# A change to a kernel

A Trainium2 kernel in raw Bass. Each change is traced through the code before it is run; then its result is given, and at the end why.

## The inputs

The reference program's inputs, by name, type and shape:

~~~text
x: float32 [32, 256, 256]
ctx_1024: float32 [32, 256, 256]
L0_xattn_Wq: float32 [256, 256]
L0_xattn_Wk: float32 [256, 256]
L0_xattn_Wv: float32 [256, 256]
L1_xattn_norm1_w: float32 [256]
L1_xattn_norm1_b: float32 [256]
L1_xattn_norm2_w: float32 [256]
L1_xattn_norm2_b: float32 [256]
L1_xattn_norm3_w: float32 [256]
L1_xattn_norm3_b: float32 [256]
L1_xattn_gamma1: float32 [256]
L1_xattn_gamma2: float32 [256]
L1_xattn_fc1_w: float32 [4, 256]
L1_xattn_fc1_b: float32 [4]
L1_xattn_fc2_w: float32 [256, 4]
L1_xattn_fc2_b: float32 [256]
~~~

## The kernel

This version passes the check below. Parts that the changes do not touch are left out, as marked.

~~~python
from contextlib import ExitStack
import concourse.bass as bass
from concourse import mybir
F32 = mybir.dt.float32
BF16 = mybir.dt.bfloat16
I32 = mybir.dt.int32
ALU = mybir.AluOpType
ACT = mybir.ActivationFunctionType
AX = mybir.AxisListType
P = 128
B = 32
N = 256
D = 256
NT = N // P
DC = D // P
TILES = B * NT
NH = 16
DK = D // NH
H = 4
U = H + 2
EPS = 1e-5
VW = 32
SCALE1 = float(D) ** -0.5
RSQRT_SEED = float(0x5F3759DF)
NEWTON = 3
SLOTS = 8
TBANK = (3, 4, 2)
GROUP = TILES // 2
LATE = {20: (0,), 22: (1,), 23: (2,), 24: (3,), 25: (4,), 26: (5,), 27: (6,), 28: (7,), 29: (8,)}
NEXT = {0: (0,), 2: (3,), 3: (4,), 5: (7,), 7: (8,)}
SBANK1 = (0, 1, 5)
SLOTS_L = ((0, 1, 3), (3, 1, 2), (5, 1, 1))
SLOTS_R = ((0, 3, 2), (1, 3, 2), (2, 1, 1))
QUADS = B // 4
SLOT = 64
SU = 6 * U
CO = 2 * H + 2
SC = 6 * CO
HP = [(8 * o + 2 * i + e, 8 * o + 2 * i + e + 2) for o in range(2) for e in range(2) for i in (0, 2)]
NHP = len(HP)
COLS = {}
_n = 0
for _name, _w in (("w1", 2), ("b1", 2), ("w2", 2), ("b2", 2), ("w3", 2), ("b3", 2), ("g1", 2), ("g2", 2),
                  ("even", 1), ("odd", 1), ("fc1b", H), ("a5", DC * (H + 1)), ("fc1", DC * H)):
    COLS[_name] = (_n, _n + _w)
    _n += _w
NPAR = _n
def build(nc, x, ctx, x0t, c0t, wqt, wkt, wvt, params, out):
    stack = ExitStack()
    def sb(name, shape, dt=F32):
        return stack.enter_context(nc.sbuf_tensor(name, shape, dt))
    def sem(name):
        return stack.enter_context(nc.semaphore(name))
    psum = stack.enter_context(nc.psum_tensor("psum", [P, 8 * 512], F32))
    bank = [psum[:, 512 * i:512 * (i + 1)] for i in range(8)]
    def tiles(ap, w=256):
        return ap[:, 0:2 * w].rearrange("p (a b) -> p a b", a=2)
# ... lines 58 to 78 left out
    XT = sb("XT", [P, 4, DC, 2 * N])
    Fall = sb("Fall", [P, B, DC, N])
    nmax = sb("nmax", [P, 2, NT])
    E = sb("E", [P, 2, NT * N])
    PT = sb("PT", [P, 8, NT * N])
# ... lines 84 to 86 left out
    OA = sb("OA", [P, QUADS, NT, 4, H + 1])
    a5c = sb("a5c", [P, DC, H + 1])
    MT = sb("MT", [P, DC, U])
    prodQ = sb("prodQ", [P, DC, (H + 1) ** 2])
    prodK = sb("prodK", [P, DC, U * U])
    Q = sb("Q", [P, (H + 1) ** 2])
    K = sb("K", [P, U * U])
# ... lines 94 to 100 left out
    u = sb("u", [P, TILES, U])
    uK = sb("uK", [P, TILES, U])
    w1s, b1s = sb("w1s", [P, DC]), sb("b1s", [P, DC])
    fc1s = sb("fc1s", [P, DC, H])
    g12 = sb("g12", [P, DC])
    cut = sb("cut", [P, TILES, CO])
# ... lines 107 to 113 left out
    RT = sb("RT", [P, DC * P], BF16)
# ... lines 115 to 117 left out
    PT2 = PT[:, :, :].rearrange("p (a m) n -> p a m n", m=2)
    big = kv
    o2T = wqT
    rB = sb("rB", [P, TILES])
    cT = sb("cT", [P, 2, 2 * NT * P], BF16)
    oT = XT[:, 3, :, :]
    def c_(name, i=None, w=None):
        a, b = COLS[name]
        return par[:, a:b] if i is None else par[:, a + i:a + i + 1]
    par_in, q_in, k_in, v_in = sem("par_in"), sem("q_in"), sem("k_in"), sem("v_in")
    consts = sem("consts")
# ... lines 129 to 143 left out
    oq_mm, oTq_ok, ob_mm, o_saved = sem("oq_mm"), sem("oTq_ok"), sem("ob_mm"), sem("o_saved")
    alg = sem("alg")
    mean_mm, qk_mm, gelu_ok = sem("mean_mm"), sem("qk_mm"), sem("gelu_ok")
    r_mm, rt_ok, zero_ok = sem("r_mm"), sem("rt_ok"), sem("zero_ok")
# ... lines 148 to 151 left out
    o2T_ok, back_mm = sem("o2T_ok"), sem("back_mm")
    ct_mm, cT_ok, f_mm, fin_ok = sem("ct_mm"), sem("cT_ok"), sem("f_mm"), sem("fin_ok")
    summed_ok = sem("summed_ok")
    h_ok, co_ok, sC_ok, pads_ok = sem("h_ok"), sem("co_ok"), sem("sC_ok"), sem("pads_ok")
    out_done = sem("out_done")
# ... lines 157 to 159 left out
    PAIRS = B // 2
    EARLY = 3
    LEAD = 1
    def halves(v):
        return v.rearrange("p (t d) -> p t d", t=NT)
    def stat(pair, side, m, t, k):
        return bn[:, pair % 4, side, m, 3 * t + k:3 * t + k + 1]
    def root_of(pair, side, m, t):
        return rstd[:, pair % 4, side, NT * m + t:NT * m + t + 1]
    ALG = {}
    def slots(to, w, place):
        a, step, n = place
        return to[:, :, 0:6 * w].rearrange("p t (s k) -> p t s k", k=w)[:, :, a:a + step * (n - 1) + 1:step, :]
    def repeated(v, n):
        return v.unsqueeze(2).to_broadcast([P, v.shape[1], n, v.shape[2]])
    def EH(n):
        return E[:, n, :] if n < 2 else PT[:, 4 + n, :]
    SBANK = ((bank[3], bank[4]), (bank[2], bank[7]))
    def scored(p):
        return psum[:, 1024 * (1 - p % 2):1024 * (2 - p % 2)]
    def score_bank(p, m):
        return bank[2 * (1 - p % 2) + m]
    STORED = tuple(range(PAIRS))
    def result(n):
        return {13: (2, 3), 15: (0, 1)}.get(n, (6, 7))
    def results(n):
        a, _ = result(n)
        return psum[:, 512 * a:512 * (a + 2)]
    def pair(n):
        return Fall[:, 2 * n:2 * n + 2, :, :].rearrange("p b c n -> p (b c n)")
    TURNS = [(p, 0) for p in range(EARLY)] + [(p, 1) for p in range(EARLY)] \
        + [(p, side) for p in range(EARLY, PAIRS) for side in range(2)]
    def turns_to(p, side):
        return 2 * TURNS.index((p, side)) + 2
    def members(g):
        return slice(GROUP * g, GROUP * (g + 1))
    def quarter(h):
        return slice(GROUP + GROUP // 2 * h, GROUP + GROUP // 2 * (h + 1))
    def couple(v, q, t, half):
        first = 8 * q + 4 * t + 2 * half
        return v[:, first:first + 2, :].rearrange("p m r -> p (m r)")
    block = stack.enter_context(nc.Block())
    @block.sync
    def _(sp):
        sp.dma_start(par[:, :], params).then_inc(par_in, 16)
        for dst, src, arrived in ((x0T, x0t, q_in), (wqT, wqt, q_in), (c0T, c0t, k_in), (wkT, wkt, k_in),
                                  (wvT, wvt, v_in)):
            sp.dma_start(dst[:, :, :], src).then_inc(arrived, 16)
        for p in range(PAIRS):
            if p >= SLOTS // 2:
                sp.wait_ge(t_mm, turns_to(p - SLOTS // 2, 1))
            for src, dst, arrived in ((c_d, cN, c_in), (x_d, xN, x_in)):
                for b in (2 * p, 2 * p + 1):
                    sp.dma_start(dst[:, b % SLOTS, :], src[b, :, :]).then_inc(arrived[b % SLOTS], 16)
        for n, b in ((n, b) for n in STORED for b in (2 * n, 2 * n + 1)):
            sp.wait_ge(fin_ok, n + 1 + (b == B - 1))
            sp.dma_start(out_d[b, :, :], Fall[:, b, :, :].rearrange("p c n -> p (c n)")).then_inc(out_done, 16)
        sp.wait_ge(out_done, 16 * B)
    @block.vector
    def _(dve):
        count = [0]
        def link(ins, name=None):
            ins.then_inc(alg, 1)
            count[0] += 1
            dve.wait_ge(alg, count[0])
            if name:
                ALG[name] = count[0]
        def left_cut(v, left, to, w):
            link(dve.tensor_copy(slots(to, w, SLOTS_L[0]), repeated(v, 3)))
            link(dve.tensor_tensor(left, v, to[:, :, 0:w], ALU.subtract))
        def left_rest(left, to, w):
            link(dve.tensor_copy(slots(to, w, SLOTS_L[1]), repeated(left, 2)))
            link(dve.tensor_tensor(to[:, :, 5 * w:6 * w], left, to[:, :, 3 * w:4 * w], ALU.subtract))
        def left_cuts(v, left, to, w):
            left_cut(v, left, to, w)
            left_rest(left, to, w)
        def right_cuts(v, left, to, w):
            link(dve.tensor_copy(slots(to, w, SLOTS_R[0]), repeated(v, 2)))
            link(dve.tensor_copy(to[:, :, 5 * w:6 * w], v))
            link(dve.tensor_tensor(left, v, to[:, :, 0:w], ALU.subtract))
            link(dve.tensor_copy(slots(to, w, SLOTS_R[1]), repeated(left, 2)))
            link(dve.tensor_tensor(to[:, :, 2 * w:3 * w], left, to[:, :, w:2 * w], ALU.subtract))
# ... lines 242 to 244 left out
        a5 = c_("a5").rearrange("p (c k) -> p c k", c=DC)
        link(dve.tensor_scalar(w1s[:, :], c_("w1"), SCALE1, None, ALU.mult))
        link(dve.tensor_scalar(b1s[:, :], c_("b1"), SCALE1, None, ALU.mult))
        link(dve.tensor_scalar(fc1s[:, :, :], c_("fc1").rearrange("p (c k) -> p c k", c=DC), 1.0 / SCALE1, None,
                               ALU.mult), "scaled")
        dve.wait_ge(mean_mm, 1)
        link(dve.tensor_tensor(a5c[:, :, :], a5, bank[6][:, 0:H + 1].unsqueeze(1).to_broadcast([P, DC, H + 1]),
                               ALU.subtract))
        for c in range(DC):
            link(dve.tensor_scalar(MT[:, c, 0:H + 1], a5c[:, c, :], c_("w3", c), None, ALU.mult))
            link(dve.tensor_copy(MT[:, c, U - 1:U], c_("b3", c)))
        for dst, src, n in ((prodQ, a5c, H + 1), (prodK, MT, U)):
            for c in range(DC):
                link(dve.tensor_tensor(dst[:, c, :].rearrange("p (i j) -> p i j", i=n),
                                       src[:, c, :].unsqueeze(2).to_broadcast([P, n, n]),
                                       src[:, c, :].unsqueeze(1).to_broadcast([P, n, n]), ALU.mult), "prods")
        def output_operand(part):
            if part == 0:
                link(dve.tensor_tensor(g12[:, :], c_("g1"), c_("g2"), ALU.mult))
                for c in range(DC):
                    link(dve.tensor_scalar(Rt[:, c, 0:H], a5[:, c, 0:H], c_("g2", c), None, ALU.mult))
                    link(dve.tensor_scalar(Rt[:, c, H:CO], MT[:, c, :], g12[:, c:c + 1], None, ALU.mult))
                    link(dve.scalar_tensor_tensor(Rt[:, c, CO - 1:CO], a5[:, c, H:H + 1], c_("g2", c),
                                                  Rt[:, c, CO - 1:CO], ALU.mult, ALU.add))
                dve.wait_ge(zero_ok, 4)
            else:
                left_cuts(Rt[:, :, :], Rcut[:, :, :], stR[:, :, part - 1, :], CO)
                ALG["stR"] = count[0]
        output_operand(0)
        dve.wait_ge(k_mm, 1)
        for e, m in enumerate(("even", "odd")):
            dve.tensor_scalar(kTm[:, e, :, :], tiles(bank[1]), c_(m), None, ALU.mult).then_inc(kT_ok, 1)
        dve.wait_ge(qk_mm, 1)
        link(dve.tensor_copy(Q[:, :], bank[5][:, 0:(H + 1) ** 2]))
# ... lines 279 to 281 left out
        def statistics(b, side):
            src, arrived = ((cN, c_in), (xN, None))[side]
            if side == 0:
                dve.wait_ge(c_in[b % SLOTS], 16 * (b // SLOTS + 1))
            elif b < 4:
                dve.wait_ge(y_first, b + 1)
            else:
                dve.wait_ge(y_ok, b - 3)
            dve.bn_stats(bn[:, (b // 2) % 4, side, b % 2, :],
                         src[:, b % SLOTS, :].rearrange("p (t d) -> p d t", t=NT)).then_inc(st_ok, 1)
            stats[0] += 1
        def variances(p):
            sides = slice(1, 2) if p < EARLY else slice(0, 2)
            dve.wait_ge(st_ok, stats[0])
            if p >= EARLY:
                dve.tensor_scalar(nmean[:, p % 4, :].rearrange("p (m t) -> p m t", t=NT),
                                  bn[:, p % 4, 0, :, :].rearrange("p m (t k) -> p m t k", t=NT)[:, :, :, 1],
                                  -1.0, None, ALU.mult).then_inc(nmean_ok, 1)
            dve.tensor_scalar(vps[:, p % 4, sides, :].rearrange("p s (m t) -> p s m t", t=NT),
                              bn[:, p % 4, sides, :, :].rearrange("p s m (t k) -> p s m t k", t=NT)[:, :, :, :, 2],
                              1.0 / D, EPS, ALU.mult, ALU.add).then_inc(vps_ok, 1)
        def normal(b):
            p, m = b // 2, b % 2
            dve.wait_ge(root_ok, p + 1)
            for t in range(NT):
                own = xN[:, b % SLOTS, t * D:(t + 1) * D]
                dve.tensor_scalar(own, own, stat(p, 1, m, t, 1), root_of(p, 1, m, t), ALU.subtract, ALU.mult)\
                    .then_inc(zy_ok, 1)
        for p in range(NHP + 1):
            if p < NHP:
# ... lines 312 to 314 left out
                for m in range(2):
                    dve.tensor_reduce(hmax[:, 2 * (p % 2) + m, :], tiles(SBANK[p % 2][m]), AX.X, ALU.max, negate=True)\
                        .then_inc(max0_ok, 1)
            if p >= 1:
# ... lines 319 to 322 left out
            if p < NHP:
                if p < 2 * EARLY:
                    statistics(p, 0)
                elif p == 2 * EARLY:
                    dve.wait_ge(st_ok, 2 * EARLY)
                    dve.tensor_scalar(nmean[:, 0:EARLY, :].rearrange("p q (m t) -> p q m t", t=NT),
                                      bn[:, 0:EARLY, 0, :, :].rearrange("p q m (t k) -> p q m t k", t=NT)[:, :, :, :, 1],
                                      -1.0, None, ALU.mult).then_inc(vps_first, 1)
                    dve.tensor_scalar(vps[:, 0:EARLY, 0, :].rearrange("p q (m t) -> p q m t", t=NT),
                                      bn[:, 0:EARLY, 0, :, :].rearrange("p q m (t k) -> p q m t k", t=NT)[:, :, :, :, 2],
                                      1.0 / D, EPS, ALU.mult, ALU.add).then_inc(vps_first, 1)
        dve.wait_ge(o0_mm, NHP // 2)
        dve.tensor_copy(oT[:, 1, :], bank[1][:, :]).then_inc(oT_ok[1], 1)
        dve.wait_ge(ot_mm, 1)
        for t in range(NT):
            o = bank[5 + t][:, :].rearrange("p (h k) -> p h k", h=NH)
            dve.reciprocal(hsum[:, t, :].unsqueeze(2), o[:, :, DK:DK + 1]).then_inc(hsum_ok, 1)
        for t in range(NT):
            o = bank[5 + t][:, :].rearrange("p (o e j k) -> p o e j k", o=2, e=2, j=4)
            to = tgt2[:, t, :].rearrange("p (o j e k) -> p o e j k", o=2, j=4, e=2)
            by = hsum[:, t, :].rearrange("p (o e j) -> p o e j", o=2, e=2)
            dve.wait_ge(hsum_ok, t + 1)
            for half in range(2):
                dve.tensor_tensor(to[:, half], o[:, half, :, :, 0:DK],
                                  by[:, half].unsqueeze(3).to_broadcast([P, 2, 4, DK]), ALU.mult).then_inc(tgt2_ok, 1)
        def spread(ap, w):
            return ap.unsqueeze(2).to_broadcast([P, ap.shape[1], w])
        def produced(n):
            return big[:, 0:GROUP * n * n].rearrange("p (t j i) -> p t j i", t=GROUP, j=n)
        def products(v, m, n):
            link(dve.tensor_tensor(produced(n), v.unsqueeze(2).to_broadcast([P, GROUP, n, n]),
                                   m.rearrange("p (j i) -> p j i", j=n).unsqueeze(1).to_broadcast([P, GROUP, n, n]),
                                   ALU.mult))
        def newton(v, y, t):
            link(dve.tensor_tensor(t, y, y, ALU.mult))
            link(dve.scalar_tensor_tensor(t, t, -0.5, v, ALU.mult, ALU.mult))
            link(dve.scalar_tensor_tensor(y, t, 1.5, y, ALU.add, ALU.mult))
        def second_left(h):
            G = quarter(h)
            dve.wait_ge(summed_ok, 4 + 4 * (h + 1))
            left_cuts(uK[:, G, :], cut[:, G, 0:U], sU[:, 0, G, :], U)
            ALG["left", 1 + h] = count[0]
        def algebra(g, part):
            G = members(g)
            oa = OA[:, :, :, :, :].rearrange("p q t i k -> p (q t i) k")[:, G, :]
            w5, v, y, t = W5[:, G, :], var[:, G], r3[:, G], t3[:, G]
            if part == 0:
                dve.wait_ge(o_saved, QUADS // 2 * (g + 1))
                link(dve.reciprocal(rA[:, G].unsqueeze(2), oa[:, :, H:H + 1]))
                link(dve.tensor_tensor(hpre[:, G, :], oa[:, :, 0:H], spread(rA[:, G], H), ALU.mult))
                link(dve.tensor_tensor(hpre[:, G, :], hpre[:, G, :], c_("fc1b").unsqueeze(1).to_broadcast([P, GROUP, H]),
                                       ALU.add), ("hpre", g))
            elif part == 1:
                dve.wait_ge(gelu_ok, g + 1)
                dve.wait_ge(zero_ok, 6)
                products(ha[:, G, :], Q[:, :], H + 1)
            elif part == 2:
                link(dve.tensor_reduce(w5, produced(H + 1), AX.X, ALU.add))
            elif part == 3:
                if g == 1:
                    dve.wait_ge(summed_ok, 4)
                link(dve.tensor_tensor(w5, w5, ha[:, G, :], ALU.mult))
                link(dve.tensor_reduce(v, w5, AX.X, ALU.add))
                link(dve.tensor_scalar(v, v, EPS, None, ALU.add))
                link(dve.tensor_scalar(y.bitcast(I32), v.bitcast(I32), 1, None, ALU.logical_shift_right))
                link(dve.tensor_scalar(y.bitcast(I32), y.bitcast(I32), -1.0, RSQRT_SEED, ALU.mult, ALU.add))
                newton(v, y, t)
            elif part == 4:
                newton(v, y, t)
                newton(v, y, t)
                link(dve.tensor_tensor(u[:, G, 0:H + 1], ha[:, G, :], spread(y, H + 1), ALU.mult), ("u", g))
            elif part == 5:
                products(u[:, G, :], K[:, :], U)
            elif part == 6:
                link(dve.tensor_reduce(uK[:, G, :], produced(U), AX.X, ALU.add))
            elif part == 7:
                left_cut(uK[:, G, :], cut[:, G, 0:U], sU[:, 0, G, :], U)
            else:
                left_rest(cut[:, G, 0:U], sU[:, 0, G, :], U)
                ALG["left", g] = count[0]
        def add(b):
            dve.wait_ge(tgt2_ok, 2 * NT)
            dve.wait_ge(x_in[b], 16)
            dve.tensor_tensor(xN[:, b, :], xN[:, b, :], tgt2[:, :, :].rearrange("p t d -> p (t d)"), ALU.add)\
                .then_inc(y_first, 1)
        add(0)
        add(1)
        statistics(0, 1)
        statistics(1, 1)
        variances(0)
        add(2)
        add(3)
        normal(0)
        normal(1)
# ... lines 417 to 424 left out
        def maximum(b):
            dve.wait_ge(s_mm, b + 1)
            if b >= 2:
                dve.wait_ge(exp_ok, 2 * b - 2)
            dve.tensor_reduce(nmax[:, b % 2, :], tiles(bank[SBANK1[b % 3]]), AX.X, ALU.max, negate=True)\
                .then_inc(max_ok, 1)
        def by_batch(v, w):
            return v.rearrange("p (t i k) -> p t i k", t=NT, i=4)[:, :, :, 0:w]
        def values(q):
            dve.wait_ge(vb_mm, q + 1)
            if q >= 2:
                dve.wait_ge(oq_mm, q - 1)
            dve.tensor_copy(V1[:, q % 2, :, :, 0:H], by_batch(bank[6][:, 0:N], H)).then_inc(V1_ok, 1)
        def saved(q):
            dve.wait_ge(ob_mm, q + 1)
            dve.tensor_copy(OA[:, q, :, :, :], by_batch(bank[7][:, 0:N], H + 1)).then_inc(o_saved, 1)
        for b in range(B):
            k, m, q = b // 2, b % 2, b // 4
            if k + 3 < PAIRS:
                statistics(b + 6, 0)
                statistics(b + 6, 1)
# ... lines 446 to 448 left out
            if b % 4 == 2:
                values(q)
            if b % 4 == 3 and q >= 1:
                saved(q - 1)
            if k + 2 < PAIRS:
                normal(b + 4)
            if b == 18:
                output_operand(2)
            for part in LATE.get(b, ()):
                algebra(0, part)
        def maxima(p):
            dve.wait_ge(s2_mm, p + 1)
            if p >= 2:
                dve.wait_ge(m_mm, p - 1)
            dve.tensor_reduce(nm2[:, p % 2, :, 0:NT], scored(p).rearrange("p (m t k) -> p m t k", m=2, t=NT), AX.X,
                              ALU.max, negate=True).then_inc(max2_ok, 1)
        def collected(q):
            dve.wait_ge(o2_mm, q + 1)
            if q >= 2:
                dve.wait_ge(back_mm, q - 1)
            dve.tensor_copy(o2T[:, q % 2, :], bank[5][:, 0:N]).then_inc(o2T_ok, 1)
        def returned(q):
            own = slice(8 * q, 8 * (q + 1))
            dve.wait_ge(back_mm, q + 1)
            o = bank[5][:, 0:NT * P].rearrange("p (t k) -> p t k", k=VW)
            dve.reciprocal(rB[:, own].unsqueeze(2), o[:, :, U - 1:U]).then_inc(h_ok, 1)
            dve.wait_ge(h_ok, q + 1)
            dve.tensor_tensor(co[:, own, H:CO - 1], o[:, :, 0:H + 1], spread(rB[:, own], H + 1), ALU.mult)\
                .then_inc(co_ok, 1)
        def finish(n):
            dve.wait_ge(f_mm, n + 1)
            if n < PAIRS - 1:
                dve.tensor_tensor(pair(n), results(n), pair(n), ALU.add).then_inc(fin_ok, 1)
            else:
                for m in range(2):
                    own = Fall[:, 2 * n + m, :, :].rearrange("p c n -> p (c n)")
                    dve.tensor_tensor(own, bank[result(n)[m]], own, ALU.add).then_inc(fin_ok, 1)
        maxima(0)
        saved(QUADS - 1)
        for p in range(2 * QUADS + 5):
            if p + 1 < PAIRS:
                maxima(p + 1)
            if p % 2 == 0 and 2 <= p < 2 * QUADS + 2:
                collected((p - 2) // 2)
            if p % 2 == 1 and 3 <= p < 2 * QUADS + 1:
                returned((p - 3) // 2)
            if p == 2 * QUADS:
                returned(QUADS - 1)
            if p >= 5:
                finish(p - 5)
            for part in NEXT.get(p, ()):
                if part < 7:
                    algebra(1, part)
                else:
                    second_left(part - 7)
    @block.gpsimd
    def _(pool):
# ... lines 506 to 529 left out
        pool.memset(sC[:, :, SC:SLOT], 0.0).then_inc(zero_ok, 1)
        def add(b):
            pool.wait_ge(x_in[b % SLOTS], 16 * (b // SLOTS + 1))
            if b == 4:
                pool.wait_ge(tgt2_ok, 2 * NT)
                pool.wait_ge(zy_ok, 4)
            pool.tensor_tensor(xN[:, b % SLOTS, :], xN[:, b % SLOTS, :], tgt2[:, :, :].rearrange("p t d -> p (t d)"),
                               ALU.add).then_inc(y_ok, 1)
        def root(p):
            sides = slice(1, 2) if p < EARLY else slice(0, 2)
            n = 2 * NT * (1 if p < EARLY else 2)
            pool.wait_ge(vps_ok, p + 1)
            pool.tensor_tensor(rstd[:, p % 4, sides, :].rearrange("p s k -> p (s k)"),
                               vps[:, p % 4, sides, :].rearrange("p s k -> p (s k)"), minus_half[:, 0:n], ALU.pow)\
                .then_inc(root_ok, 1)
        def normal(b):
            p, m = b // 2, b % 2
            if p < EARLY:
                pool.wait_ge(root_first, 1)
            else:
                pool.wait_ge(nmean_ok, p - EARLY + 1)
                pool.wait_ge(root_ok, p + 1)
            for t in range(NT):
                own = cN[:, b % SLOTS, t * D:(t + 1) * D]
                pool.tensor_scalar(own, own, nmean[:, p % 4, NT * m + t:NT * m + t + 1], root_of(p, 0, m, t), ALU.add,
                                   ALU.mult)\
                    .then_inc(zc_ok, 1)
        pool.wait_ge(consts, 13)
# ... lines 558 to 563 left out
        root(0)
        add(4)
        root(1)
        add(5)
        for b in range(B):
            k, m = b // 2, b % 2
            if k + 3 < PAIRS:
                add(b + 6)
            if m == 0 and k + 2 < PAIRS:
                root(k + 2)
            if EARLY <= k + 2 < PAIRS:
                normal(b + 4)
        sums = [0]
        def summed(ins):
            ins.then_inc(summed_ok, 1)
            sums[0] += 1
            pool.wait_ge(summed_ok, sums[0])
        def produced(n, T):
            return big[:, 0:T * n * n].rearrange("p (t j i) -> p t j i", t=T, j=n)
        def products(v, m, n, T):
            summed(pool.tensor_tensor(produced(n, T), v.unsqueeze(2).to_broadcast([P, T, n, n]),
                                      m.rearrange("p (j i) -> p j i", j=n).unsqueeze(1).to_broadcast([P, T, n, n]),
                                      ALU.mult))
        def weights5():
            G = members(1)
            pool.wait_ge(gelu_ok, 2)
            pool.wait_ge(alg, ALG["left", 0])
            products(ha[:, G, :], Q[:, :], H + 1, GROUP)
            q = produced(H + 1, GROUP)
            summed(pool.tensor_tensor(q[:, :, :, 0:2], q[:, :, :, 0:2], q[:, :, :, 2:4], ALU.add))
            summed(pool.tensor_tensor(q[:, :, :, 0:1], q[:, :, :, 0:1], q[:, :, :, 1:2], ALU.add))
            summed(pool.tensor_tensor(W5[:, G, :].unsqueeze(3), q[:, :, :, 0:1], q[:, :, :, 4:5], ALU.add))
        def keyed(h):
            G = quarter(h)
            if h == 0:
                pool.wait_ge(alg, ALG["u", 1])
            products(u[:, G, :], K[:, :], U, GROUP // 2)
            q = produced(U, GROUP // 2)
            summed(pool.tensor_tensor(q[:, :, :, 0:3], q[:, :, :, 0:3], q[:, :, :, 3:6], ALU.add))
            summed(pool.tensor_tensor(q[:, :, :, 0:1], q[:, :, :, 0:1], q[:, :, :, 1:2], ALU.add))
            summed(pool.tensor_tensor(uK[:, G, :].unsqueeze(3), q[:, :, :, 0:1], q[:, :, :, 2:3], ALU.add))
        def right(g):
            G = members(0) if g == 0 else quarter(g - 1)
            to, own, left = sU[:, 1, G, :], u[:, G, :], cutR[:, G, :]
            pool.wait_ge(alg, ALG["u", min(g, 1)])
            pool.wait_ge(zero_ok, 6)
            pool.tensor_copy(slots(to, U, SLOTS_R[0]), repeated(own, 2)).then_inc(right_ok, 1)
            pool.tensor_copy(to[:, :, 5 * U:6 * U], own).then_inc(right_ok, 1)
            pool.tensor_copy(co[:, G, 0:H], ha[:, G, 0:H]).then_inc(right_ok, 1)
            pool.wait_ge(right_ok, 6 * g + 3)
            pool.tensor_tensor(left, own, to[:, :, 0:U], ALU.subtract).then_inc(right_ok, 1)
            pool.wait_ge(right_ok, 6 * g + 4)
            pool.tensor_copy(slots(to, U, SLOTS_R[1]), repeated(left, 2)).then_inc(right_ok, 1)
            pool.wait_ge(right_ok, 6 * g + 5)
            pool.tensor_tensor(to[:, :, 2 * U:3 * U], left, to[:, :, U:2 * U], ALU.subtract).then_inc(right_ok, 1)
        def output_cuts(q):
            own = slice(8 * q, 8 * (q + 1))
            to, v, left = sC[:, own, :], co[:, own, :], cut[:, own, :]
            pool.wait_ge(co_ok, q + 1)
            pool.tensor_copy(slots(to, CO, SLOTS_R[0]), repeated(v, 2)).then_inc(sC_ok, 1)
            pool.tensor_copy(to[:, :, 5 * CO:6 * CO], v).then_inc(sC_ok, 1)
            pool.wait_ge(sC_ok, 5 * q + 2)
            pool.tensor_tensor(left, v, to[:, :, 0:CO], ALU.subtract).then_inc(sC_ok, 1)
            pool.wait_ge(sC_ok, 5 * q + 3)
            pool.tensor_copy(slots(to, CO, SLOTS_R[1]), repeated(left, 2)).then_inc(sC_ok, 1)
            pool.wait_ge(sC_ok, 5 * q + 4)
            pool.tensor_tensor(to[:, :, 2 * CO:3 * CO], left, to[:, :, CO:2 * CO], ALU.subtract).then_inc(sC_ok, 1)
        right(0)
        weights5()
        output_cuts(0)
        keyed(0)
        right(1)
        output_cuts(1)
        keyed(1)
        right(2)
        for q in range(2, QUADS):
            output_cuts(q)
    @block.scalar
    def _(act):
        act.wait_ge(q_mm, 1)
        act.activation(qT[:, :, :], tiles(bank[0]), ACT.Copy, scale=float(DK) ** -0.5).then_inc(qT_ok, 1)
        act.wait_ge(consts, 10)
        for t in range(NT):
            act.wait_ge(v_mm, t + 1)
            act.activation(v1[:, t, :, 0:DK], bank[(2, 7)[t]][:, 0:D].rearrange("p (h k) -> p h k", h=NH),
                           ACT.Copy).then_inc(v1_ok, 1)
        for p in range(NHP + 1):
            for m in range(2):
                if p < NHP:
                    act.wait_ge(max0_ok, 2 * p + m + 1)
                    if p >= 2:
                        act.wait_ge(p0_mm, 2 * (p - 1))
                    n = 2 * (p % 2) + m
                    for t in range(NT):
                        act.activation(EH(n)[:, t * N:(t + 1) * N], SBANK[p % 2][m][:, t * N:(t + 1) * N], ACT.Exp,
                                       bias=hmax[:, n, t:t + 1]).then_inc(exp0_ok, 1)
                if m == 0 and p >= 1:
                    act.wait_ge(p0_mm, 2 * p - 1)
                    if p >= 4:
                        act.wait_ge(o0_mm, (p - 4) // 2 + 1)
# ... lines 664 to 667 left out
        def evacuate(p, side):
            for c in range(DC):
# ... lines 670 to 672 left out
                if side == 0:
# ... lines 674 to 676 left out
                    act.activation(XT[:, p % 4, c, :], own, ACT.Identity, bias=b1s[:, c:c + 1], scale=w1s[:, c:c + 1])\
                        .then_inc(evac_ok, 1)
                else:
                    act.activation(Fall[:, 2 * p:2 * p + 2, c, :], tiles(own), ACT.Identity, bias=c_("b2", c),
                                   scale=c_("w2", c)).then_inc(evac_ok, 1)
        def hidden(g):
            act.wait_ge(alg, ALG["hpre", g])
            act.activation(ha[:, members(g), 0:H], hpre[:, members(g), :], ACT.Gelu).then_inc(gelu_ok, 1)
        def turned_values(q):
            act.wait_ge(vt_mm, q + 1)
            if q >= 1:
                act.wait_ge(vb_mm, q)
            act.activation(vT[:, :], bank[6][:, 0:N], ACT.Copy).then_inc(vT_ok, 1)
        def applied(q):
            act.wait_ge(oq_mm, q + 1)
            if q >= 1:
                act.wait_ge(ob_mm, q)
            act.activation(oTq[:, :], bank[7][:, 0:N], ACT.Copy).then_inc(oTq_ok, 1)
        def weights_copied(b):
            act.wait_ge(et_mm, b + 1)
            if b >= 8:
                act.wait_ge(oq_mm, (b - 8) // 4 + 1)
            act.activation(PT[:, b % 8, :], bank[SBANK1[b % 3]], ACT.Copy).then_inc(PT_ok, 1)
        def exponentials(b):
            act.wait_ge(max_ok, b + 1)
            if b >= 2:
                act.wait_ge(et_mm, b - 1)
            for t in range(NT):
                act.activation(E[:, b % 2, t * N:(t + 1) * N], bank[SBANK1[b % 3]][:, t * N:(t + 1) * N], ACT.Exp,
                               bias=nmax[:, b % 2, t:t + 1]).then_inc(exp_ok, 1)
        def turned(p):
            act.wait_ge(st_mm, p + 1)
            if p >= 2:
                act.wait_ge(s2_mm, p - 1)
            act.activation(sT[:, p % 2, :], bank[4][:, 0:NT * P].bitcast(BF16), ACT.Copy).then_inc(sT_ok[p % 2], 1)
# ... lines 712 to 714 left out
        for b in range(B):
            k, m, q = b // 2, b % 2, b // 4
            if k + 1 < PAIRS and (m == 1 or k + 1 >= EARLY):
                evacuate(k + 1, m)
            if b >= 1:
                weights_copied(b - 1)
            exponentials(b)
            if b % 4 == 1:
                turned_values(q)
            if b % 4 == 2 and q >= 1:
                applied(q - 1)
            if b == 21:
# ... lines 727 to 730 left out
            if b == 30:
                turned(0)
        weights_copied(B - 1)
        turned(1)
        def maxima_turned(p):
            act.wait_ge(m_mm, p + 1)
            if p >= 2:
                act.wait_ge(s2m_mm, p - 1)
            act.activation(nm2T[:, p % 2, :], bank[5][0:2 * VW, 0:P // 2].bitcast(BF16), ACT.Copy).then_inc(m_ok, 1)
        def weights(p):
            act.wait_ge(s2m_mm, p + 1)
            if p >= 4:
                act.wait_ge(o2_mm, p // 2 - 1)
            if p == 2:
                act.wait_ge(oq_mm, QUADS)
            act.activation(PT2[:, p % 4, :, :].rearrange("p m n -> p (m n)"),
                           scored(p), ACT.Exp).then_inc(exp2_ok, 1)
        def output_turned(q):
            act.wait_ge(ct_mm, q + 1)
            if q >= 2:
                act.wait_ge(f_mm, 2 * q - 2)
            act.activation(cT[:, q % 2, :], bank[4][:, 0:NT * P].bitcast(BF16), ACT.Copy).then_inc(cT_ok, 1)
        for p in range(2 * QUADS + 4):
            if p < PAIRS:
                maxima_turned(p)
            if p == 0:
                applied(QUADS - 1)
            if p == 1:
                hidden(1)
            if p + 2 < PAIRS:
                turned(p + 2)
            if p < PAIRS:
                weights(p)
            if p % 2 == 0 and p >= 4:
                output_turned((p - 4) // 2)
    @block.tensor
    def _(pe):
        def keep_busy(n, b):
            for _ in range(n):
                pe.matmul(bank[b][:, 0:P], ident[:, :], ident[:, :], start=True, stop=True)
        pe.wait_ge(consts, 4)
        keep_busy(7, 4)
        pe.wait_ge(par_in, 16)
        pe.wait_ge(consts, 9)
        a5 = c_("a5").rearrange("p (c k) -> p c k", c=DC)
        for c in range(DC):
            last = pe.matmul(bank[6][:, 0:H + 1], meanw[:, :], a5[:, c, :], start=c == 0, stop=c == DC - 1)
        last.then_inc(mean_mm, 1)
        for arrived, n, w, src, b, done in ((q_in, 32, wqT, x0T, 0, q_mm), (k_in, 32, wkT, c0T, 1, k_mm)):
            pe.wait_ge(arrived, n)
            for o in range(2):
                for c in range(DC):
                    last = pe.matmul(bank[b][:, o * N:(o + 1) * N], w[:, c, o * P:(o + 1) * P], src[:, c, :],
                                     start=c == 0, stop=c == DC - 1)
            last.then_inc(done, 1)
        def operand_products():
            pe.wait_ge(alg, ALG["prods"])
            for dst, w, src, n in ((0, meanw, prodQ, (H + 1) ** 2), (64, scalew, prodK, U * U)):
                for c in range(DC):
                    last = pe.matmul(bank[5][:, dst:dst + n], w[:, :], src[:, c, :], start=c == 0, stop=c == DC - 1)
            last.then_inc(qk_mm, 1)
        def value_projection(t):
            for c in range(DC):
                last = pe.matmul(bank[(2, 7)[t]][:, 0:D], c0T[:, c, t * P:(t + 1) * P], wvT[:, c, :],
                                 start=c == 0, stop=c == DC - 1)
            last.then_inc(v_mm, 1)
# ... lines 797 to 800 left out
        pe.wait_ge(kT_ok, 2)
        def turned(p, side):
            z = (cN, xN)[side]
            for c in range(DC):
                n = turns_to(p, side) - 2 + c
                if n >= 3:
                    pe.wait_ge(evac_ok, n - 2)
                for m in range(2):
                    pe.wait_ge((zc_ok, zy_ok)[side], 2 * (2 * p + m) + 2)
                    for t in range(NT):
                        last = pe.transpose(bank[TBANK[n % 3]][:, m * N + t * P:m * N + (t + 1) * P],
                                            z[:, (2 * p + m) % SLOTS, t * D + c * P:t * D + (c + 1) * P], ident[:, :])
                last.then_inc(t_mm, 1)
        for p in range(NHP + 2):
# ... lines 815 to 827 left out
            if 1 <= p <= NHP:
                if p == 1:
                    pe.wait_ge(alg, ALG["QK"])
                for m in range(2):
                    if p >= 2:
# ... lines 833 to 839 left out
                    last.then_inc(p0_mm, 1)
            if p >= 3 and p % 2 == 1:
                f = (p - 3) // 2
                if f == 0:
# ... lines 844 to 860 left out
        for p in range(EARLY):
            turned(p, 0)
        keep_busy(11, 7)
        def score(b):
            p, m = b // 2, b % 2
            pe.wait_ge(evac_ok, turns_to(p, 1))
            if b >= 3:
                pe.wait_ge(PT_ok, b - 2)
            for t in range(NT):
                for c in range(DC):
                    last = pe.matmul(bank[SBANK1[b % 3]][:, t * N:(t + 1) * N], Fall[:, b, c, t * P:(t + 1) * P],
                                     XT[:, p % 4, c, m * N:(m + 1) * N], start=c == 0, stop=c == DC - 1)
            last.then_inc(s_mm, 1)
        def weights_turned(b):
            pe.wait_ge(exp_ok, 2 * b + 2)
            for k in range(NT):
                for t in range(NT):
                    last = pe.transpose(bank[SBANK1[b % 3]][:, k * N + t * P:k * N + (t + 1) * P],
                                        E[:, b % 2, t * N + k * P:t * N + (k + 1) * P], ident[:, :])
            last.then_inc(et_mm, 1)
        def project(q):
            pe.wait_ge(evac_ok, turns_to(2 * q + 1, 0))
            if q == 0:
                pe.wait_ge(tgt2_ok, 2 * NT)
            else:
                pe.wait_ge(V1_ok, q)
            for c in range(DC):
                for i in range(4):
                    last = pe.matmul(bank[6][VW * i:VW * i + H, 0:N], fc1s[:, c, :],
                                     XT[:, (2 * q + i // 2) % 4, c, (i % 2) * N:(i % 2 + 1) * N],
                                     start=c == 0, stop=c == DC - 1, skip_group_check=True)
            last.then_inc(vt_mm, 1)
        def project_back(q):
            pe.wait_ge(vT_ok, q + 1)
            for t in range(NT):
                last = pe.transpose(bank[6][:, t * P:(t + 1) * P], vT[:, t * P:(t + 1) * P], ident[:, :])
            last.then_inc(vb_mm, 1)
        def apply(q):
            pe.wait_ge(PT_ok, 4 * q + 4)
            pe.wait_ge(V1_ok, q + 1)
            if q >= 1:
                pe.wait_ge(o_saved, q)
            for k in range(NT):
                for i in range(4):
                    last = pe.matmul(bank[7][VW * i:VW * i + H + 1, 0:N], V1[:, q % 2, k, i, :],
                                     PT[:, (4 * q + i) % 8, k * N:(k + 1) * N], start=k == 0, stop=k == NT - 1,
                                     skip_group_check=True)
            last.then_inc(oq_mm, 1)
        def apply_back(q):
            pe.wait_ge(oTq_ok, q + 1)
            for t in range(NT):
                last = pe.transpose(bank[7][:, t * P:(t + 1) * P], oTq[:, t * P:(t + 1) * P], ident[:, :])
            last.then_inc(ob_mm, 1)
        turned(0, 1)
        def turn(p):
            if p >= 1:
                pe.wait_ge(sT_ok[(p - 1) % 2], (p + 1) // 2)
            if p >= 7 and p % 2 == 1:
                pe.wait_ge(cT_ok, (p - 5) // 2)
            if p == 0:
                pe.wait_ge(rt_ok, 1)
                pe.wait_ge(pads_ok, 2)
                pe.wait_ge(alg, ALG["left", 0])
                pe.wait_ge(right_ok, 6)
                pe.wait_ge(zero_ok, 6)
            if p in (QUADS, QUADS + QUADS // 2):
                h = (p - QUADS) // (QUADS // 2)
                pe.wait_ge(alg, ALG["left", 1 + h])
                pe.wait_ge(right_ok, 12 + 6 * h)
            for side in range(2):
                for t in range(NT):
                    k = (side * NT + t) * P // 2
                    last = pe.transpose(bank[4][:, k:k + P // 2].bitcast(BF16), couple(sU[:, side, :, :], p // 2, t, p % 2),
                                        identb[:, :])
            last.then_inc(st_mm, 1)
        def scores(p):
            pe.wait_ge(sT_ok[p % 2], p // 2 + 1)
            if p == 0:
                pe.wait_ge(evac_ok, 4 * PAIRS)
            elif p == 1:
                pe.wait_ge(PT_ok, B)
            else:
                pe.wait_ge(exp2_ok, p - 1)
            for k in range(NT):
                for m in range(2):
                    rows = slice(SLOT * m, SLOT * m + SU)
                    last = pe.matmul(score_bank(p, m)[:, k * N:(k + 1) * N],
                                     sT[rows, p % 2, k * P:(k + 1) * P], sT[rows, p % 2, NT * P:2 * NT * P],
                                     start=k == 0, stop=True, skip_group_check=True)
            last.then_inc(s2_mm, 1)
        def maxima_turn(p):
            pe.wait_ge(max2_ok, p + 1)
            if p >= 3 and p % 2 == 1:
                pe.wait_ge(o2T_ok, (p - 1) // 2)
            if p >= 4 and p % 2 == 0:
                pe.wait_ge(co_ok, (p - 2) // 2)
            pe.transpose(bank[5][0:2 * VW, 0:P // 2].bitcast(BF16), nm2[:, p % 2, :, :].rearrange("p m r -> p (m r)"),
                         identb[:, :]).then_inc(m_mm, 1)
        def shift(p):
            pe.wait_ge(m_ok, p + 1)
            for t in range(NT):
                for m in range(2):
                    rows = slice(VW * m, VW * m + NT)
                    last = pe.matmul(tiles(score_bank(p, m))[:, :, t * P:(t + 1) * P],
                                     sel[rows, t * P:(t + 1) * P],
                                     nm2T[rows, p % 2, :].unsqueeze(1).to_broadcast([NT, NT, P]), start=False, stop=True,
                                     skip_group_check=True)
            last.then_inc(s2m_mm, 1)
        def attend(q):
            pe.wait_ge(exp2_ok, 2 * q + 2)
            pe.wait_ge(m_ok, min(2 * q + 3, PAIRS))
            if q == QUADS - 1:
                pe.wait_ge(co_ok, q)
            for k in range(NT):
                for i in range(4):
                    last = pe.matmul(bank[5][VW * i:VW * i + U, 0:N], u[:, 8 * q + 4 * k + i, :],
                                     PT2[:, (2 * q + i // 2) % 4, i % 2, k * N:(k + 1) * N], start=k == 0, stop=k == NT - 1,
                                     skip_group_check=True)
            last.then_inc(o2_mm, 1)
        def back(q):
            pe.wait_ge(o2T_ok, q + 1)
            pe.wait_ge(m_ok, min(2 * q + 4, PAIRS))
            for t in range(NT):
                last = pe.transpose(bank[5][:, t * P:(t + 1) * P], o2T[:, q % 2, t * P:(t + 1) * P], ident[:, :])
            last.then_inc(back_mm, 1)
        def output_turn(q):
            pe.wait_ge(sC_ok, 5 * q + 5)
            k = min(2 * q + 6, PAIRS - 1)
            pe.wait_ge(sT_ok[k % 2], k // 2 + 1)
            for half in range(2):
                for t in range(NT):
                    k = (half * NT + t) * P // 2
                    last = pe.transpose(bank[4][:, k:k + P // 2].bitcast(BF16), couple(sC, q, t, half), identb[:, :])
            last.then_inc(ct_mm, 1)
        def output(n):
            pe.wait_ge(cT_ok, n // 2 + 1)
            if n == 14:
                pe.wait_ge(fin_ok, 13)
            elif n in (13, 15):
                pe.wait_ge(exp2_ok, PAIRS)
            elif n >= 1:
                pe.wait_ge(fin_ok, n)
            for c in range(DC):
                for m in range(2):
                    rows = slice(SLOT * m, SLOT * m + SC)
                    last = pe.matmul(bank[result(n)[m]][:, c * N:(c + 1) * N], RT[rows, c * P:(c + 1) * P],
                                     cT[rows, (n // 2) % 2, (n % 2) * N:(n % 2 + 1) * N], start=True, stop=True)
            last.then_inc(f_mm, 1)
        for b in range(B + 1):
            k, m, q = b // 2, b % 2, b // 4
            if k + 1 < PAIRS and (m == 1 or k + 1 >= EARLY):
                turned(k + 1, m)
            if b < B:
                score(b)
            if b % 4 == 1 and q < QUADS:
                project(q)
            if b % 4 == 2:
                project_back(q)
                if q >= 1:
                    apply(q - 1)
            if b % 4 == 3 and q >= 1:
                apply_back(q - 1)
            if b == 31:
                scores(0)
            if b == B:
                pe.wait_ge(V1_ok, QUADS)
                keep_busy(4, 6)
            if b >= 1:
                weights_turned(b - 1)
            if b == 29:
                pe.wait_ge(evac_ok, 62)
                pe.wait_ge(alg, ALG["stR"])
                for c in range(DC):
                    last = pe.transpose(bank[4][:, c * P // 2:(c + 1) * P // 2].bitcast(BF16),
                                        stR[:, c, :, :].rearrange("p m r -> p (m r)"), identb[:, :])
                last.then_inc(r_mm, 1)
            if b == 30:
                turn(0)
            if b == 31:
                turn(1)
        for p in range(2 * QUADS + 5):
            if p < PAIRS:
                maxima_turn(p)
            if p == 0:
                keep_busy(3, 6)
                apply(QUADS - 1)
            if p + 1 < PAIRS:
                scores(p + 1)
            if p == 0:
                apply_back(QUADS - 1)
            if p + 2 < PAIRS:
                turn(p + 2)
            if p < PAIRS:
                shift(p)
                keep_busy(5 if p < 5 else 2, 5)
            if p == 2 * QUADS:
                attend(QUADS - 1)
                output(p - 5)
                back(QUADS - 1)
                output_turn(QUADS - 2)
            else:
                if p % 2 == 0:
                    if 2 <= p < 2 * QUADS:
                        attend((p - 2) // 2)
                    if 4 <= p < 2 * QUADS + 4:
                        output_turn((p - 4) // 2)
                elif 3 <= p < 2 * QUADS + 1:
                    back((p - 3) // 2)
                if p >= 5:
                    output(p - 5)
    stack.close()
def kernel(**inputs):
    import numpy as np
    import concourse.bacc as bacc
    from concourse.bass_utils import run_bass_kernel_spmd
    a = {k: np.asarray(v) for k, v in inputs.items()}
    def columns(v):
        return v.reshape(DC, P, -1).transpose(1, 0, 2).reshape(P, -1)
    def by_feature(m):
        return m.T.reshape(DC, P, -1).transpose(1, 0, 2)
    def tokens(m):
        return m.reshape(P, NT, D).transpose(1, 0, 2).reshape(N, D)
    even = (np.arange(P) // DK % 2 == 0).astype(np.float32)
    pieces = {
        "w1": columns(a["L1_xattn_norm1_w"]), "b1": columns(a["L1_xattn_norm1_b"]),
        "w2": columns(a["L1_xattn_norm2_w"]), "b2": columns(a["L1_xattn_norm2_b"]),
        "w3": columns(a["L1_xattn_norm3_w"]), "b3": columns(a["L1_xattn_norm3_b"]),
        "g1": columns(a["L1_xattn_gamma1"]), "g2": columns(a["L1_xattn_gamma2"]),
        "even": even[:, None], "odd": np.logical_not(even)[:, None].astype(np.float32),
        "fc1b": np.broadcast_to(a["L1_xattn_fc1_b"][None, :], (P, H)),
        "a5": columns(np.concatenate([a["L1_xattn_fc2_w"], a["L1_xattn_fc2_b"][:, None]], axis=1)),
        "fc1": columns(a["L1_xattn_fc1_w"].T),
    }
    arrays = {
        "x": a["x"], "ctx": a["ctx_1024"],
        "x0t": by_feature(tokens(a["x"][0])), "c0t": by_feature(tokens(a["ctx_1024"][0])),
        "wqt": by_feature(a["L0_xattn_Wq"]), "wkt": by_feature(a["L0_xattn_Wk"]), "wvt": by_feature(a["L0_xattn_Wv"]),
        "params": np.concatenate([pieces[k] for k in COLS], axis=1),
    }
    arrays = {k: np.ascontiguousarray(v) for k, v in arrays.items()}
    nc = bacc.Bacc("TRN2", target_bir_lowering=False, num_devices=1)
    args = [nc.dram_tensor(k, v.shape, mybir.dt.from_np(v.dtype), kind="ExternalInput").ap() for k, v in arrays.items()]
    args.append(nc.dram_tensor("out", (B, P, DC, N), F32, kind="ExternalOutput").ap())
    build(nc, *args)
    got = run_bass_kernel_spmd(nc, [arrays], core_ids=[0]).results[0]["out"]
    return got.reshape(B, P, DC, NT, P).transpose(0, 4, 3, 2, 1).reshape(B, N, D)
~~~

## The check

Each version is built for the chip and then run in the instruction-level simulator with its race detector on. The run must end, and the outputs must be finite and agree with the reference within bounds. A version can fail by a data race, a semaphore race, a deadlock, NaN or inf, wrong values, a read of memory that it has not written, or a refusal by the build. The simulator fills memory that was never written with NaN and refuses most reads of bytes that still belong to an earlier tile.

## Change 1, to the kernel above

~~~diff
--- before.py
+++ after.py
@@ -27,7 +27,7 @@
 TBANK = (3, 4, 2)
 GROUP = TILES // 2
 LATE = {20: (0,), 22: (1,), 23: (2,), 24: (3,), 25: (4,), 26: (5,), 27: (6,), 28: (7,), 29: (8,)}
-NEXT = {0: (0,), 2: (3,), 3: (4,), 5: (7,), 7: (8,)}
+NEXT = {0: (0,), 2: (3,), 3: (4,), 4: (7,), 7: (8,)}
 SBANK1 = (0, 1, 5)
 SLOTS_L = ((0, 1, 3), (3, 1, 2), (5, 1, 1))
 SLOTS_R = ((0, 3, 2), (1, 3, 2), (2, 1, 1))
@@ -359,7 +359,14 @@
             link(dve.scalar_tensor_tensor(y, t, 1.5, y, ALU.add, ALU.mult))
         def second_left(h):
             G = quarter(h)
-            dve.wait_ge(summed_ok, 4 + 4 * (h + 1))
+            if h == 0:
+                q = big[:, 1024:1024 + GROUP // 2 * U * U].rearrange("p (t j i) -> p t j i", t=GROUP // 2, j=U)
+                link(dve.tensor_tensor(q, u[:, G, :].unsqueeze(2).to_broadcast([P, GROUP // 2, U, U]),
+                                       K[:, :].rearrange("p (j i) -> p j i", j=U).unsqueeze(1)
+                                       .to_broadcast([P, GROUP // 2, U, U]), ALU.mult))
+                link(dve.tensor_reduce(uK[:, G, :], q, AX.X, ALU.add))
+            else:
+                dve.wait_ge(summed_ok, 8)
             left_cuts(uK[:, G, :], cut[:, G, 0:U], sU[:, 0, G, :], U)
             ALG["left", 1 + h] = count[0]
         def algebra(g, part):
@@ -595,8 +602,6 @@
             summed(pool.tensor_tensor(W5[:, G, :].unsqueeze(3), q[:, :, :, 0:1], q[:, :, :, 4:5], ALU.add))
         def keyed(h):
             G = quarter(h)
-            if h == 0:
-                pool.wait_ge(alg, ALG["u", 1])
             products(u[:, G, :], K[:, :], U, GROUP // 2)
             q = produced(U, GROUP // 2)
             summed(pool.tensor_tensor(q[:, :, :, 0:3], q[:, :, :, 0:3], q[:, :, :, 3:6], ALU.add))
@@ -631,12 +636,12 @@
         right(0)
         weights5()
         output_cuts(0)
-        keyed(0)
         right(1)
         output_cuts(1)
         keyed(1)
+        output_cuts(2)
         right(2)
-        for q in range(2, QUADS):
+        for q in range(3, QUADS):
             output_cuts(q)
     @block.scalar
     def _(act):
@@ -757,12 +762,14 @@
                 applied(QUADS - 1)
             if p == 1:
                 hidden(1)
-            if p + 2 < PAIRS:
+            if p + 2 < PAIRS and p not in (QUADS - 2, QUADS + 2):
                 turned(p + 2)
             if p < PAIRS:
                 weights(p)
             if p % 2 == 0 and p >= 4:
                 output_turned((p - 4) // 2)
+            if p in (QUADS - 2, QUADS + 2):
+                turned(p + 2)
     @block.tensor
     def _(pe):
         def keep_busy(n, b):
@@ -917,6 +924,8 @@
                 pe.wait_ge(sT_ok[(p - 1) % 2], (p + 1) // 2)
             if p >= 7 and p % 2 == 1:
                 pe.wait_ge(cT_ok, (p - 5) // 2)
+            if p in (QUADS, QUADS + 4):
+                pe.wait_ge(cT_ok, (p - 4) // 2)
             if p == 0:
                 pe.wait_ge(rt_ok, 1)
                 pe.wait_ge(pads_ok, 2)
@@ -985,7 +994,7 @@
             last.then_inc(back_mm, 1)
         def output_turn(q):
             pe.wait_ge(sC_ok, 5 * q + 5)
-            k = min(2 * q + 6, PAIRS - 1)
+            k = min(2 * q + (5 if q in (1, 3) else 6), PAIRS - 1)
             pe.wait_ge(sT_ok[k % 2], k // 2 + 1)
             for half in range(2):
                 for t in range(NT):
@@ -1048,11 +1057,11 @@
                 scores(p + 1)
             if p == 0:
                 apply_back(QUADS - 1)
-            if p + 2 < PAIRS:
+            if p + 2 < PAIRS and p not in (QUADS - 2, QUADS + 2):
                 turn(p + 2)
             if p < PAIRS:
                 shift(p)
-                keep_busy(5 if p < 5 else 2, 5)
+                keep_busy({0: 5, 1: 14, 6: 6}.get(p, 7 if p < 6 else 2), 5)
             if p == 2 * QUADS:
                 attend(QUADS - 1)
                 output(p - 5)
@@ -1068,6 +1077,8 @@
                     back((p - 3) // 2)
                 if p >= 5:
                     output(p - 5)
+                if p in (QUADS - 2, QUADS + 2):
+                    turn(p + 2)
     stack.close()
 def kernel(**inputs):
     import numpy as np
~~~

### Trace

1. The diff, hunk by hunk.
 - `NEXT`: DVE part 7, `second_left(0)`, moves from p=5 to p=4.
 - `second_left`: h=0 makes its own product in `big[:, 1024:...]` and reduces into `uK`; the wait for h=1 becomes `summed_ok` 8.
 - `keyed`: loses the wait on `ALG["u", 1]`.
 - Pool order: `keyed(0)` goes; `output_cuts(2)` runs before `right(2)`; the loop starts at 3.
 - ACT: `turned(8)` and `turned(12)` move behind `output_turned(1)` and `output_turned(3)` (p=6, p=10).
 - PE `turn`: p in (8, 12) adds a `cT_ok` wait.
 - PE `output_turn`: the awaited k is 2q+5 for q in (1, 3).
 - PE loop: `turn(8)` and `turn(12)` move to the end of p=6 and p=10; `keep_busy` counts on bank 5 change.

2. Sizes for `second_left(0)`. TILES=64, GROUP=32, quarter(0) = tiles 32..47, 16 of them. U*U=36, so the product has 576 elements at 1024..1599. The operands have shape [P,16,6,6], the form `products` uses; `tensor_reduce` over the last axis gives [P,16,6], the shape of `uK[:, G, :]`. Both are fp32 in SBUF, legal for VectorE. Is `big` (=`kv`) long enough? Its allocation is in a left-out line; printed uses reach 32*36=1152. No printed line contradicts 1600, so that remains open, not a finding.

3. Who else touches 1024..1599? Pool's `weights5` uses `produced(5, 32)`, 0..799; `keyed(1)` uses 0..575. Both are disjoint from it. DVE's own group-0 `products(..., U)` covered 0..1151, but each `link` waits for completion before the next instruction. If the earlier attention values lie there, DVE has passed `dve.wait_ge(o0_mm, NHP // 2)` and `dve.wait_ge(ot_mm, 1)` long before. No access is left unordered among the printed lines.

4. Are `u` and `K` ready at p=4? `u[:, G, 0:H + 1]` for group 1 is written in part 4 at p=3 with a `link`; parts 0, 3 and 4 run at p=0, 2, 3. Column U-1 of `u` is set up outside the printed part; DVE passed `dve.wait_ge(zero_ok, 6)` in group 0 part 1 and read the same column in part 5. `K` precedes all this on DVE. The new product therefore reads written data, and `uK` rows 32..47 now have DVE as their only writer. `left_cuts` follows the linked reduce.

5. `summed_ok` count. `weights5` makes 4 (product and three adds). Without `keyed(0)`, `keyed(1)` makes 5..8. Part 3 of group 1 waits 4, and `second_left(1)` waits 8, reached only when the last add of `keyed(1)` into `uK` is done. The old 12 is unreachable and is no longer asked: the h=1 branch says `dve.wait_ge(summed_ok, 8)`.

6. Waits that left with the removed code. Does `keyed(1)` read `u` unordered? `right(1)` runs before it on Pool and contains `pool.wait_ge(alg, ALG["u", min(g, 1)])` with g=1. Pool's sequencer has passed that value. For `big`, the reuse after `weights5` is ordered by `summed`, which waits after every instruction. The two extra `link` calls shift later `alg` numbers, but `ALG` records `count[0]` at build, and the gpsimd and tensor blocks follow the vector block.

7. Pool order and counts. New order: right(0), weights5, cuts 0, right(1), cuts 1, keyed(1), cuts 2, right(2), cuts 3..7. `right_ok` goes 6, 12, 18 in g order, matching `6 * g + 3`; `sC_ok` still goes in q order, 5 each. `output_cuts(2)` uses tiles 16..23, whose `co[:, G, 0:H]` came from `right(0)`. Tiles 48..63 first matter to cuts 6. Its `left` buffer, `cut` rows 16..23, is disjoint from rows 32..63 used by `second_left`.

8. Can the moved `right(2)` deadlock? It now lies behind `co_ok` 3, from `returned(2)` at DVE p=7. That needs `back(2)` at PE p=7. `right_ok` 18 is first demanded by `turn(12)` at PE p=10. `second_left(1)` at DVE p=7 comes after `returned(2)` in that iteration and needs `keyed(1)`, behind cuts 1, needing `co_ok` 2 from DVE p=5. `turn(8)` at PE p=6 needs `right_ok` 12, from `right(1)`, behind cuts 0 (`co_ok` 1, DVE p=3) and `u` (p=3); and `ALG["left", 1]` from DVE p=4. Every arrow points back in iterations or stays within p=7, where `back(2)` waits for neither `returned(2)` nor `second_left(1)`, so there is no cycle here.

9. Bank 4 order on PE. Old: turn(8), output_turn(1). New: turn(6), output_turn(0) at p=4; turn(7) at p=5; output_turn(1), output(1), turn(8) at p=6; turn(9); turn(10), output_turn(2) at p=8; turn(11); output_turn(3), output(5), turn(12) at p=10; turn(13). Each `turn` and `output_turn` writes columns 0..255 of bank 4, so each must wait for ACT's copy of its predecessor there.
 - output_turn(1): k=7, `sT_ok[1]` ≥ 4, i.e. pairs 1,3,5,7 copied. The old k=8 would have waited for a later turn.
 - turn(8): `sT_ok[1]` ≥ 4 and new `cT_ok` ≥ 2, output turns 0 and 1 copied.
 - turn(9): `sT_ok[0]` ≥ 5 covers turn(8). turn(10): `sT_ok[1]` ≥ 5 covers turn(9).
 - output_turn(2): k=10, `sT_ok[0]` ≥ 6. turn(11): `cT_ok` ≥ 3.
 - output_turn(3): k=11, `sT_ok[1]` ≥ 6. turn(12): `cT_ok` ≥ 4.
 - turn(13): `sT_ok[0]` ≥ 7 covers turn(12). Later turns, such as output_turn(6) with k=15, use the old pattern.
 Every predecessor is named by a wait.

10. ACT against PE at p=6. ACT: maxima_turned(6), weights(6), output_turned(1), turned(8). PE: maxima_turn(6), scores(7), shift(6), attend(2), output_turn(1), output(1), turn(8).
 weights(6) needs `s2m_mm` 7 from shift(6) and `o2_mm` 2 from attend(1) at p=4. attend(2) needs `exp2_ok` 6 and `m_ok` 7, both before weights(6). output_turned(1) needs `ct_mm` 2. output(1) needs only `cT_ok` 1 and `fin_ok` 1. turn(8) then gets `cT_ok` 2, and turned(8) gets `st_mm` 9; its `s2_mm` 7 frees sT slot 0 after scores(6).
 At p=7, scores(8) needs `sT_ok[0]` 5 from turned(8). ACT reaches maxima_turned(7) afterwards, and PE's maxima_turn(7) precedes scores(8). At p=10 the same pattern holds: output_turned(3) needs `f_mm` 4, from output(3) at PE p=8; output_turn(3) needs `sC_ok` 20, from cuts 3 after `returned(3)` at p=9. No hang.

11. `keep_busy`. Counts are 5, 14, 7, 7, 7, 7, 6, then 2, all writing `bank[5][:, 0:P]` at the old place. Before them `shift(p)` waits `m_ok` p+1, so ACT has read the maxima; earlier reads by DVE are ordered by maxima_turn's `o2T_ok` (odd p) and `co_ok` (even p). Only the number of writes grows. Each has `start=True`, and attend begins with `start=k == 0`, so no stale sum is added: the Trainium skill states that the first matmul's flag clears the accumulate bits over its bank and quadrants.

12. Weighing. Semaphore totals, buffer rows, bank 4 turnover and engine order all close. The riskiest new access is `big[:, 1024:1600]`: its ordering closes with the disjoint Pool ranges and the linked DVE order, while its bound rests on an allocation left out. The riskiest reorder, turn(8) after output_turn(1), closes with `pe.wait_ge(cT_ok, (p - 4) // 2)` and the adjusted k. The forecast is that the version passes.

Verdict before the run: it passes the check (chance of passing: 88 in 100).

### Result

The version passed the check. It also gave the right result on a Trainium2 chip.

## Why change 1 passed

A near version deadlocked:

~~~text
DeadlockException: Deadlock detected!
simulate(): machine quiescent with 20 timeline(s) still parked — deadlock:
  core 0 I-1298: parked on SemWait { wait: SyncWait { sync_type: semaphore, id: 190, ant_name: Some("co_ok"), wait_mode: sem_ge_imm, wait_value: Some(3), wait_reg: None }, receive_overhead_ns: 35 }
  core 0 I-139: parked on SemWait { wait: SyncWait { sync_type: semaphore, id: 187, ant_name: Some("fin_ok"), wait_mode: sem_ge_imm, wait_value: Some(2), wait_reg: None }, receive_overhead_ns: 0 }
[cut]
~~~

From that version to this one:

~~~diff
--- before.py
+++ after.py
@@ -925,4 +925,6 @@
             if p >= 7 and p % 2 == 1:
                 pe.wait_ge(cT_ok, (p - 5) // 2)
+            if p in (QUADS, QUADS + 4):
+                pe.wait_ge(cT_ok, (p - 4) // 2)
             if p == 0:
                 pe.wait_ge(rt_ok, 1)
@@ -993,5 +995,5 @@
         def output_turn(q):
             pe.wait_ge(sC_ok, 5 * q + 5)
-            k = min(2 * q + 6, PAIRS - 1)
+            k = min(2 * q + (5 if q in (1, 3) else 6), PAIRS - 1)
             pe.wait_ge(sT_ok[k % 2], k // 2 + 1)
             for half in range(2):
~~~

The order on bank 4 could most easily have broken. PE now issues `turn(8)` at the end of p=6, after `output_turn(1)`, and ACT's `turned(8)` follows `output_turned(1)`.

With the near version's `k = min(2 * q + 6, PAIRS - 1)`, `output_turn(1)` has k=8 and needs `sT_ok[0]` ≥ 5. Only `turned(8)` gives the fifth increment; it needs `st_mm` 9 from `turn(8)`, behind that wait in PE's program. ACT also stops first, at `ct_mm` 2.

The message fits PE stopped there. `fin_ok` 2 needs `output(1)`, which follows; the waiter is likely the output DMA of pair 1. `co_ok` 3 needs `back(2)` at p=7; the waiter is likely Pool's `output_cuts(2)`. PE's own wait is not in the printed part.

`(5 if q in (1, 3) else 6)` makes k=7: `sT_ok[1]` ≥ 4, already issued. In the passing kernel `turn(8)` preceded `output_turn(1)`, so k=8 was right.

The reversal also needs `pe.wait_ge(cT_ok, (p - 4) // 2)`: `turn(8)` waits for `cT_ok` 2 before overwriting bank 4. Without that line alone: not run. The same holds at `turn(12)` and `output_turn(3)`: k=11, `cT_ok` 4.

The rule comes from the code: a wait must not need an increment that later work of its own queue enables.

The trace in hindsight. The forecast was right. 

Step 9 decided it: it names the copy awaited by each writer of bank 4 from `output_turn(1)` to `turn(13)` and notes that the old k=8 "would have waited for a later turn", which is the near version's deadlock. Step 10 follows ACT and PE through p=6 and finds no cycle.

Step 2 left open whether `big` reaches element 1599, as the allocation is not printed. The build and run settle that the added product is accepted and reads written data. The chip result was also right, so the pass does not rest on the simulator alone.

To carry over. When a buffer's writers are reordered on one queue, recompute for each writer which earlier copy it must await, and check that no wait names a copy whose producer now comes later on that queue.
